# A change to a kernel

A Trainium2 kernel in raw Bass. Each change is traced through the code before it is run; then its result is given, and at the end why.

## The inputs

From the reference program:

~~~python
kernel_name = 'mk_lm_tower_d1_tok_ids512_r4_1aec15'
~~~

The reference program's inputs, by name, type and shape:

~~~text
x: int32 [8, 256]
fside_BSS_pre_trace: float32 [8, 256, 256]
fside_BSS_post_trace: float32 [8, 256, 256]
fside_BSS_attention: float32 [8, 256, 256]
L0_tok_latent_pre_weight: float32 [1, 256, 256]
L0_tok_latent_post_weight: float32 [1, 256, 256]
L0_tok_latent_pre_tau_s: float32 [1, 256, 256]
L0_tok_latent_post_tau_s: float32 [1, 256, 256]
L0_tok_v_w: float32 [128, 256]
L0_tok_v_b: float32 [128]
L0_attn_W_qkvb: float32 [1544, 128]
L0_attn_W_o: float32 [128, 512]
L0_attn_ln_g: float32 [128]
L0_attn_ln_b: float32 [128]
L0_ffn_and_w1: float32 [160, 160]
L0_ffn_and_b1: float32 [160]
L0_ffn_and_w2: float32 [160, 160]
L0_ffn_and_b2: float32 [160]
L0_ffn_or_w1: float32 [160, 160]
L0_ffn_or_b1: float32 [160]
L0_ffn_or_w2: float32 [160, 160]
L0_ffn_or_b2: float32 [160]
L0_ffn_xor_w1: float32 [160, 160]
L0_ffn_xor_b1: float32 [160]
L0_ffn_xor_w2: float32 [160, 160]
L0_ffn_xor_b2: float32 [160]
~~~

## The kernel

This version passes the check below. Parts that the changes do not touch are left out, as marked.

~~~python
from contextlib import ExitStack
import numpy as np
import concourse.bass as bass
from concourse import mybir
F32 = mybir.dt.float32
BF16 = mybir.dt.bfloat16
I32 = mybir.dt.int32
ALU = mybir.AluOpType
ACT = mybir.ActivationFunctionType
AX_X = mybir.AxisListType.X
P = 128
STEPS = 8
NEUR = 256
E = 128
HEADS, DH = 8, 64
NT = STEPS * NEUR // P
NPT = P // STEPS
HALVES = NEUR // P
SB = 2
CH = STEPS // SB
FEAT = 2 * 2 * DH
XW = 2 * DH + 2
QW = 4
NQ = P // 32
COMP = 2 * HEADS * STEPS + 3 * HEADS
OFF_SUM, OFF_BETA = 2 * HEADS * STEPS, 2 * HEADS * STEPS + 2 * HEADS
GE = 160
SPLIT = 3
FLAG0 = 5 * SPLIT
ROWS = FLAG0 + 3 * SPLIT * SPLIT
OPS = 3
GIN = OPS * ROWS
HC = GE + 1
DT = 0.001
EPS = 1e-5
ROUND = 12582912.0
C_ID, C_M16, C_M4, C_CAUS, C_RAMP, C_IOTA, C_PART = 0, 128, 144, 148, 212, 276, 292
C_ALL = 294
PAIRS = NT // 2
GROUPS = NT // 4
DVE_ADDS = (0, 2)
TWO_PAIRS = 50
def av(t, off, *dims, parts=P, p0=0):
    a = t[:]
    step = a.ap[0][0]
    return bass.AP(a.tensor, a.offset + p0 * step + off, [[step, parts]] + [list(d) for d in dims])
def build(nc, spk_rows, spk_cols, pre, post, att, wpre, wpost, tpre, tpost, vwT, vb, wqkvT, woT, lng, lnb,
          w1, consts, out):
    ctx = ExitStack()
    with ctx:
        def sb(name, shape, dt=F32):
            return ctx.enter_context(nc.sbuf_tensor(name, shape, dt))
        def sem(name):
            return ctx.enter_context(nc.semaphore(name))
        cst = sb("cst", [P, C_ALL])
        X = sb("X", [P, 2, 2 * HEADS * XW])
# ... lines 57 to 64 left out
        F = sb("F", [P, 2, 2 * HEADS * FEAT])
        FT = sb("FT", [P, HEADS, 2, 2, P])
# ... lines 67 to 78 left out
        hT = sb("hT", [P, 2, 512])
        h_st = sb("h_st", [P, 2, 512])
        x_st = sb("x_st", [P, 2, 512])
        hb_tok = sb("hb_tok", [P, NT * E])
        x_tok = sb("x_tok", [P, NT * E])
        xT = sb("xT", [P, NT * E])
        stat = sb("stat", [P, 4, 6])
        mv = sb("mv", [P, 2, 4, 2])
        veps = sb("veps", [P, 2, 4])
# ... lines 88 to 104 left out
        wt = sb("wt", [P, 2, 2, HEADS * STEPS])
        wexp = X[:].rearrange("p u w -> p (u w)")[:, 0:4 * HEADS * P].rearrange("p (w u h t) -> p w u h t", w=2, u=2,
                                                                               h=HEADS)
        F_flat = F[:].rearrange("p u w -> p (u w)")
        vs = F_flat[:, 0:2048].rearrange("p (w u n) -> p w u n", w=2, u=2)
        oT = F_flat[:, 2048:4096].rearrange("p (w u c t) -> p w u c t", w=2, u=2, c=4)
        junk = F_flat[:, 4096:4096 + 4 * HC].rearrange("p (n e) -> p n e", e=HC)
        z_all = FT_flat[:, 0:NT * E]
        h2_all = FT_flat[:, NT * E:2 * NT * E]
        xa = sb("xa", [P, 2 * E])
        xn = sb("xn", [P, 2 * E])
        bits = sb("bits", [P, 2 * 64])
        top = sb("top", [P, 8])
        rem = sb("rem", [P, 8])
        nib = sb("nib", [P, 2, 4])
        flag = sb("flag", [P, 2, 3])
        Ub = sb("Ub", [P, 2, ROWS], BF16)
        om = sb("om", [P, 2, OPS])
        no = sb("no", [P, 2, OPS])
        U = sb("U", [P, 2, 2, OPS, ROWS], BF16)
        UT = sb("UT", [GIN, 2, 2, P], BF16)
        ident_b = sb("ident_b", [P, P], BF16)
        w2c = sb("w2c", [P, 2, HC])
        w1b = sb("w1b", [GIN, 3 * HC], BF16)
        w1s = sb("w1s", [GIN, 3 * HC])
        opm = sb("opm", [P, 4, 3])
        anyop = sb("anyop", [P, 4])
        act2 = sb("act2", [P, 4])
        y = sb("y", [P, 8])
        res = sb("res", [P, 8])
        hot = sb("hot", [P, 8 * 16])
        comp_d = nc.dram_tensor("comp_scratch", (NT * P, COMP), F32, kind="Internal").ap()
        w_d = nc.dram_tensor("w_scratch", (NT * P, HEADS * STEPS), F32, kind="Internal").ap()
        pqk = ctx.enter_context(nc.psum_tensor("pqk", [P, 1024], F32))
        pv = ctx.enter_context(nc.psum_tensor("pv", [P, 512], F32))
        ptr = ctx.enter_context(nc.psum_tensor("ptr", [P, 2, 512], F32))
        pgr = ctx.enter_context(nc.psum_tensor("pgr", [P, 2, 512], F32))
        pms = ctx.enter_context(nc.psum_tensor("pms", [P, 512], F32))
        ident = cst[:, C_ID:C_ID + P]
        pback = [pms, pv]
        phid = [pqk[:, 0:512], pqk[:, 512:1024]]
        s_cst, s_tau, s_wgt, s_spk, s_w = (sem(n) for n in (
            "consts_in", "taus_in", "latent_weights_in", "spikes_in", "weights_in"))
        s_trace = [sem(f"trace_in{k}") for k in range(CH)]
        s_exp = sem("latent_exp_done")
        s_lat = sem("latents_ready")
        s_dve = sem("vector_step")
        s_prod, s_pre, s_dpost = sem("pool_products"), sem("pre_trace_ready"), sem("post_trace_decayed")
        s_anew, s_atr, s_aev = sem("attention_new"), sem("attention_transposed"), sem("attention_evacuated")
        s_hmm, s_hev, s_htr, s_htok = sem("h_product"), sem("h_evacuated"), sem("h_transposed"), sem("h_in_tokens")
        s_var, s_rstd, s_hb = sem("variance_ready"), sem("rstd_ready"), sem("h_plus_bias_ready")
        s_x, s_xtr, s_xT = sem("x_ready"), sem("x_transposed"), sem("xT_ready")
        s_xs, s_qk, s_v = sem("x_staged"), sem("qk_product"), sem("v_product")
        s_relu, s_bev = sem("relu_done"), sem("beta_evacuated")
        s_f, s_ftr, s_fev = sem("features_ready"), sem("features_transposed"), sem("features_evacuated")
        s_gram, s_comp = sem("gram_ready"), sem("blocks_ready")
        s_cout = [sem("blocks_stored0"), sem("blocks_stored1")]
        s_cused, s_idb = sem("blocks_read"), sem("identity_rounded")
        s_w2 = sem("second_layer_evacuated")
        s_split, s_w1 = sem("weight_split_step"), sem("weights_split")
        s_scale, s_gstep, s_gn = sem("solve_scales_ready"), sem("pool_solve_step"), sem("gn_ready")
        s_cin, s_wc, s_wout = sem("blocks_loaded"), sem("mix_weights_solved"), sem("mix_weights_stored")
        s_wt = [sem("mix_weights_loaded0"), sem("mix_weights_loaded1")]
        s_xv = [sem("x_loaded0"), sem("x_loaded1")]
        s_vp, s_vev = sem("values_projected"), sem("values_evacuated")
        s_wexp = sem("mix_weights_expanded")
        s_oT, s_oTs, s_y, s_xa = sem("out_product"), sem("out_evacuated"), sem("wo_product"), sem("residual_added")
        s_bvar, s_brstd = sem("back_variance"), sem("back_rstd")
        s_u, s_ut, s_uts = sem("mlp_in_ready"), sem("mlp_in_transposed"), sem("mlp_in_evacuated")
        s_hid, s_mlp = sem("hidden_ready"), sem("hidden_used")
        s_hot, s_res, s_out = sem("one_hot_added"), sem("result_ready"), sem("result_stored")
        s_settled = sem("wait_carried")
        block = ctx.enter_context(nc.Block())
        def settled(eng):
            eng.sem_inc(s_settled, 1)
        def store_tile(eng, t):
            eng.dma_start(out[:, t * NPT:(t + 1) * NPT, :].rearrange("t i e -> i t e"),
                          z_all[:, t * E:(t + 1) * E]).then_inc(s_out, 16)
        @block.sync
        def _(sp):
            for credit_of, n in ((s_anew, 4), (s_atr, 2), (s_aev, 2), (s_v, 2),
                                 (s_relu, 1), (s_bev, 1), (s_f, 32), (s_ftr, 16), (s_fev, 2), (s_comp, 2),
                                 (s_cout[0], 16), (s_cout[1], 16),
                                 (s_oT, 3), (s_y, 3), (s_oTs, 2), (s_wexp, 3), (s_xa, 2), (s_hid, 3), (s_vev, 1), (s_u, 1), (s_ut, 2),
                                 (s_uts, 2), (s_mlp, 2)):
                sp.sem_inc(credit_of, n)
            sp.dma_start(lat[:, 2, :], tpre.rearrange("(f p) j -> p f j", p=P)).then_inc(s_tau, 16)
            sp.dma_start(lat[:, 3, :], tpost.rearrange("(f p) j -> p f j", p=P)).then_inc(s_tau, 16)
            sp.dma_start(lat[:, 0, :], wpre.rearrange("(f p) j -> p f j", p=P)).then_inc(s_wgt, 16)
            sp.dma_start(lat[:, 1, :], wpost.rearrange("(f p) j -> p f j", p=P)).then_inc(s_wgt, 16)
            with sp.Fori(0, HALVES) as hf:
                for k in range(CH):
                    sp.wait_ge(s_anew, hf * CH + k + 1)
                    settled(sp)
                    for n, src in enumerate((pre, post, att)):
                        sp.dma_start(trace[k][n].rearrange("p (b j) -> p b j", b=SB),
                                     src[SB * k:SB * k + SB, bass.ds(hf * P, P), :].rearrange("b p j -> p b j")
                                     ).then_inc(s_trace[k], 16)
            def store_blocks(t, u):
                sp.wait_ge(s_comp, t + (1 + 2))
                settled(sp)
                sp.wait_ge(s_bev, t + (1 + 1))
                settled(sp)
                sp.dma_start(comp_d[bass.ds(t * P, P), :], comp[:, u, :]).then_inc(s_cout[u], 16)
            def by_neuron(dram, hf):
                return dram[hf * (NT * P // 2):(hf + 1) * (NT * P // 2), :].rearrange("(p s) c -> p (s c)", s=STEPS)
            def store_tiles(t0, t1):
                with sp.Fori(0, (t1 - t0) // 2) as m:
                    for u in range(2):
                        store_blocks(m * 2 + (t0 + u), u)
            def load_half(hf):
                for u in range(2):
                    sp.wait_ge(s_cout[u], hf * 64 + (64 + 16))
                if hf:
                    sp.wait_ge(s_cused, hf)
                sp.dma_start(cc[:], by_neuron(comp_d, hf)).then_inc(s_cin, 16)
            def store_mix_weights(hf):
                sp.wait_ge(s_wc, hf + 1)
                sp.dma_start(by_neuron(w_d, hf), wc[:]).then_inc(s_wout, 16)
                sp.wait_ge(s_wout, 16 * (hf + 1))
            def load_weights(p, w):
                sp.wait_ge(s_wexp, p * 2 + 1)
                settled(sp)
                for u in range(2):
                    sp.dma_start(wt[:, w, u, :], w_d[bass.ds((p * 2 + u) * P, P), :]).then_inc(s_wt[w], 16)
            def load_x(p, w):
                if p >= 2:
                    sp.wait_ge(s_vp, 2 * (p - 1))
                sp.dma_start(xv[:, w].rearrange("p u t -> p (u t)"),
                             av(xT, p * 2 * P, [1, 2 * P])).then_inc(s_xv[w], 16)
            def store(b):
                sp.wait_ge(s_res, b + 1)
                for t in range(4 * b, 4 * b + (2 if b == PAIRS // 2 - 1 else 4)):
                    store_tile(sp, t)
            store_tiles(0, NT // 2)
            load_half(0)
            store_tiles(NT // 2, NT - 2)
            store_mix_weights(0)
            for p in range(2):
                load_weights(p, p)
                load_x(p, p)
            store_blocks(NT - 2, 0)
            store_blocks(NT - 1, 1)
            load_half(1)
            for p in range(2, PAIRS):
                if p == PAIRS // 2:
                    store_mix_weights(1)
                load_weights(p, p % 2)
                load_x(p, p % 2)
                if p == PAIRS - 2:
                    store(0)
            for b in range(1, PAIRS // 2):
                store(b)
            sp.wait_ge(s_out, 16 * NT)
        @block.gpsimd
        def _(pool):
            pool.dma_start(spk_i, spk_rows.partition_broadcast(P)).then_inc(s_spk, 16)
            pool.dma_start(col_i[:], spk_cols.rearrange("(f p) b -> p f b", p=P)).then_inc(s_spk, 16)
            pool.dma_start(cst[:], consts).then_inc(s_cst, 16)
            pool.wait_ge(s_lat, 1)
            def decay(c, between=None):
                hf, k = divmod(c, CH)
                u = c % 2
                pool.wait_ge(s_trace[k], hf * 48 + 48)
                if c >= 2:
                    pool.wait_ge(s_anew, c + 3)
                nc.gpsimd.tensor_tensor(dec_post[u].rearrange("p (b j) -> p b j", b=SB),
                                        trace[k][1].rearrange("p (b j) -> p b j", b=SB),
                                        av(lat, hf * NEUR + 3 * 512, [0, SB], [1, NEUR]),
                                        ALU.mult).then_inc(s_dpost, 1)
                nc.gpsimd.tensor_tensor(new_pre[u].rearrange("p (b j) -> p b j", b=SB),
                                        trace[k][0].rearrange("p (b j) -> p b j", b=SB),
                                        av(lat, hf * NEUR + 2 * 512, [0, SB], [1, NEUR]), ALU.mult)
                nc.gpsimd.tensor_tensor(inc_pre[u].rearrange("p (b j) -> p b j", b=SB),
                                        av(spk_f, SB * k * NEUR, [NEUR, SB], [1, NEUR]),
                                        av(lat, hf * NEUR, [0, SB], [1, NEUR]), ALU.mult).then_inc(s_prod, 1)
                if between:
                    between()
                if c not in DVE_ADDS:
                    pool.wait_ge(s_prod, c + 1)
                    nc.gpsimd.tensor_tensor(new_pre[u], new_pre[u], inc_pre[u], ALU.add).then_inc(s_pre, 1)
            def h_rstd(g):
                pool.wait_ge(s_var, g + 1)
                nc.gpsimd.tensor_tensor(rstd[:, g % 2, :], veps[:, g % 2, :], mhalf[:], ALU.pow).then_inc(s_rstd, 1)
            def h_bias(g):
                nc.gpsimd.tensor_tensor(av(hb_tok, g * 512, [E, 4], [1, E]),
                                        h_st[:, g % 2, :].rearrange("p (t e) -> p t e", e=E),
                                        av(bet, 0, [0, 4], [1, E]), ALU.add).then_inc(s_hb, 1)
            for c in range(2 * CH - 2):
                decay(c)
            decay(2 * CH - 2, lambda: h_rstd(0))
            decay(2 * CH - 1)
            pool.wait_ge(s_w, 16 * 7)
            h_bias(0)
            for g in range(1, GROUPS):
                h_rstd(g)
                h_bias(g)
            for n in range(SPLIT - 1):
                nc.gpsimd.tensor_copy(w1b[:], w1s[:]).then_inc(s_split, 1)
                pool.wait_ge(s_split, 3 * n + 1)
                nc.gpsimd.tensor_tensor(w1b[:], w1b[:], av(cst, C_PART + n, [0, 3 * HC], parts=GIN),
                                        ALU.mult).then_inc(s_split, 1)
                pool.wait_ge(s_split, 3 * n + 2)
                nc.gpsimd.tensor_tensor(w1s[:], w1s[:], w1b[:], ALU.subtract).then_inc(s_split, 1)
                pool.wait_ge(s_split, 3 * n + 3)
            nc.gpsimd.tensor_copy(w1b[:], w1s[:]).then_inc(s_w1, 1)
            def form_gn(hf):
                pool.wait_ge(s_scale, hf + 1)
                gv = gn[:].rearrange("p (t h s) -> p t h s", t=STEPS, h=HEADS)
                nc.gpsimd.tensor_tensor(gv, av(cc, 0, [1, STEPS], [16, HEADS], [COMP, STEPS]),
                                        av(rsum, 0, [0, STEPS], [2, HEADS], [2 * HEADS, STEPS]),
                                        ALU.mult).then_inc(s_gstep, 1)
                pool.wait_ge(s_gstep, hf + 1)
                nc.gpsimd.tensor_tensor(gv, gv, av(bk, 0, [HEADS, STEPS], [1, HEADS], [0, STEPS]),
                                        ALU.mult).then_inc(s_gn, 1)
            def expand(p, w, u):
                if u == 0:
                    pool.wait_ge(s_wt[w], (p - w) * 16 + 32)
                    pool.wait_ge(s_oT, p * 2 + 1)
                nc.gpsimd.tensor_tensor(wexp[:, w, u].rearrange("p h (i t) -> p h i t", t=STEPS),
                                        av(wt, (2 * w + u) * 64, [STEPS, HEADS], [0, NPT], [1, STEPS]),
                                        av(cst, C_M16, [0, HEADS], [1, NPT], [0, STEPS]),
                                        ALU.mult).then_inc(s_wexp, 1)
            def power(p, n):
                pool.wait_ge(s_bvar, p * 2 + (n + 1))
                nc.gpsimd.tensor_tensor(rstd[:, n, 0:2], veps[:, n, 0:2], mhalf[:, 0:2], ALU.pow).then_inc(s_brstd, 1)
            def serve(p, w, between=None):
                power(p, 0)
                power(p, 1)
                if between is not None:
                    form_gn(between)
                expand(p + 2, w, 0)
                expand(p + 2, w, 1)
            def add_h2(b):
                pool.wait_ge(s_hot, b + 1)
                settled(pool)
                zb = av(z_all, b * 4 * E, [1, 4 * E])
                nc.gpsimd.tensor_tensor(zb, zb, av(h2_all, b * 4 * E, [1, 4 * E]), ALU.add).then_inc(s_res, 1)
            form_gn(0)
            pool.wait_ge(s_f, 32 + 16 * NT)
            for p in range(2):
                expand(p, p, 0)
                expand(p, p, 1)
            serve(0, 0, between=1)
            serve(1, 1)
            with pool.Fori(0, PAIRS // 2 - 2) as m:
                for w in range(2):
                    serve(m * 2 + (w + 2), w)
                add_h2(m)
            for p in range(PAIRS - 2, PAIRS):
                power(p, 0)
                power(p, 1)
            add_h2(PAIRS // 2 - 2)
        @block.scalar
        def _(act):
            act.wait_ge(s_tau, 32)
            nc.scalar.activation(lat[:, 2:4, :], lat[:, 2:4, :], ACT.Exp, scale=-1.0).then_inc(s_exp, 1)
            act.wait_ge(s_exp, 1)
            nc.scalar.activation(lat[:, 2:4, :], lat[:, 2:4, :], ACT.Exp, scale=-DT).then_inc(s_exp, 1)
            act.wait_ge(s_wgt, 32)
            nc.scalar.activation(lat[:, 0:2, :], lat[:, 0:2, :], ACT.Exp).then_inc(s_exp, 1)
            act.dma_start(vw[:], vwT.rearrange("(c p) e -> p c e", p=P)).then_inc(s_w, 16)
            act.dma_start(vbias[:], vb).then_inc(s_w, 16)
            act.dma_start(wqkv[:], wqkvT).then_inc(s_w, 16)
            act.dma_start(wo[:], woT.rearrange("(c p) e -> p c e", p=P)).then_inc(s_w, 16)
            act.dma_start(gam[:], lng.partition_broadcast(P)).then_inc(s_w, 16)
            act.dma_start(bet[:], lnb.partition_broadcast(P)).then_inc(s_w, 16)
            act.dma_start(w1s[:], w1).then_inc(s_w, 16)
            def evacuate_attention(c):
                hf, k = divmod(c, CH)
                act.wait_ge(s_atr, c + (1 + 2))
                for b in range(SB):
                    last = nc.scalar.activation(
                        av(attT, hf * (P * STEPS) + SB * k + b, [NEUR * STEPS, 2], [STEPS, P]),
                        ptr[:, c % 2, b * NEUR:(b + 1) * NEUR].rearrange("p (c i) -> p c i", c=2), ACT.Copy)
                last.then_inc(s_aev, 1)
            def evacuate_h(g):
                act.wait_ge(s_hmm, g + 1)
                if g >= 2:
                    act.wait_ge(s_htr, g - 1)
                nc.scalar.activation(hT[:, g % 2, :], pgr[:, g % 2, :], ACT.Identity,
                                     bias=vbias[:]).then_inc(s_hev, 1)
            def keep_x(g):
                act.wait_ge(s_x, g + 1)
                nc.scalar.activation(av(x_tok, g * 512, [1, 512]), x_st[:, g % 2, :], ACT.Copy)
                act.wait_ge(s_xtr, g + 1)
                nc.scalar.activation(av(xT, g * 512, [1, 512]), pms[:], ACT.Copy).then_inc(s_xT, 1)
                act.wait_ge(s_xT, g + 1)
            def stage(t, u):
                act.wait_ge(s_v, t + 1)
                nc.scalar.activation(xs[:, u, :], av(xT, t * P, [1, P]), ACT.Copy).then_inc(s_xs, 1)
            def evacuate_qkv(t, u):
                xv = X[:, u, :].rearrange("p (j w) -> p j w", w=XW)
                qk = pqk[:].rearrange("p (j d) -> p j d", d=DH)
                act.wait_ge(s_qk, t + 1)
                act.wait_ge(s_f, t * 16 + 16)
                for first, sign in ((2, 1.0), (2 + DH, -1.0)):
                    for js in (slice(0, HEADS), slice(HEADS, 2 * HEADS)):
                        nc.scalar.activation(xv[:, js, first:first + DH], qk[:, js], ACT.Relu, scale=sign)
                        yield
                nc.scalar.activation(xv[:, :, 0:2], qk[:, :, DH - 2:DH], ACT.Relu, scale=-1.0).then_inc(s_relu, 1)
                yield
                act.wait_ge(s_v, t + (1 + 2))
                act.wait_ge(s_cout[u], (t - u) * 8 + 16)
                nc.scalar.activation(comp[:, u, OFF_BETA:COMP], pms[:, 0:HEADS], ACT.Exp,
                                     scale=-1.0).then_inc(s_bev, 1)
                yield
            def evacuate_tile(t, u, last=False):
                qkv = evacuate_qkv(t + 1, 1 - u)
                evacuate_features(t, heads=range(1))
                some(qkv, 2)
                evacuate_features(t, qkv, range(1, 4))
                evacuate_features(t, heads=range(4, 5))
                if not last:
                    stage(t + 2, u)
                evacuate_features(t, heads=range(5, 7))
                some(qkv, 1)
                evacuate_features(t, heads=range(7, HEADS))
            def evacuate_features(t, between=iter(()), heads=range(HEADS)):
                for h in heads:
                    act.wait_ge(s_ftr, t * 8 + (16 + h + 1))
                    nc.scalar.activation(FT[:, h].rearrange("p r q t -> p (r q t)"), ptr[:, h % 2, :],
                                         ACT.Copy).then_inc(s_fev, 1)
                    next(between, None)
            def some(steps, n):
                for _ in range(n):
                    next(steps)
            for c in range(CH):
                evacuate_attention(c)
            act.wait_ge(s_w, 16 * 7)
            evacuate_h(0)
            evacuate_attention(CH)
            evacuate_h(1)
            evacuate_attention(CH + 1)
            keep_x(0)
            stage(0, 0)
            stage(1, 1)
            evacuate_attention(CH + 2)
            qkv = evacuate_qkv(0, 0)
            some(qkv, 5)
            evacuate_attention(CH + 3)
            keep_x(1)
            qkv_1 = evacuate_qkv(1, 1)
            some(qkv_1, 2)
            evacuate_h(2)
            some(qkv, 1)
            some(qkv_1, 1)
            evacuate_features(0, qkv_1, range(2))
            stage(2, 0)
            evacuate_features(0, heads=range(2, 4))
            evacuate_h(3)
            evacuate_features(0, heads=range(4, 6))
            some(qkv_1, 1)
            evacuate_features(0, heads=range(6, HEADS))
            keep_x(2)
            qkv = evacuate_qkv(2, 0)
            evacuate_features(1, qkv, range(5))
            evacuate_features(1, heads=range(5, 6))
            some(qkv, 1)
            stage(3, 1)
            evacuate_features(1, heads=range(6, 7))
            keep_x(3)
            evacuate_features(1, heads=range(7, HEADS))
            with act.Fori(0, NT // 2 - 2) as m:
                t0 = m * 2
                for u in range(2):
                    evacuate_tile(t0 + (u + 2), u)
            evacuate_tile(NT - 2, 0, last=True)
            evacuate_features(NT - 1)
            def evacuate_out(p, w):
                for u in range(2):
                    act.wait_ge(s_oT, p * 2 + (u + 1 + 3))
                    act.wait_ge(s_y, p * 2 + 1)
                    nc.scalar.activation(oT[:, w, u].rearrange("p c t -> p (c t)"), ptr[:, u, :],
                                         ACT.Copy).then_inc(s_oTs, 1)
            def evacuate_values(p, w):
                act.wait_ge(s_oT, p * 2 + 1)
                for u in range(2):
                    act.wait_ge(s_vp, p * 2 + (u + 1))
                    nc.scalar.activation(vs[:, w, u, :], pgr[:, u, :], ACT.Copy).then_inc(s_vev, 1)
            def evacuate_mlp_in(p, w):
                act.wait_ge(s_ut, p + (1 + 2))
                act.wait_ge(s_hid, p * 2 + 1)
                nc.scalar.activation(UT[:, w].rearrange("k u t -> k (u t)"), pback[w][0:GIN, 2 * P:4 * P],
                                     ACT.Copy).then_inc(s_uts, 1)
                for u in range(2):
                    act.wait_ge(s_hid, p * 2 + (u + 1 + 3))
                    nc.scalar.activation(w2c[:, u, :], phid[u][:, 2 * HC:3 * HC], ACT.Copy).then_inc(s_w2, 1)
            evacuate_values(0, 0)
            evacuate_out(0, 0)
            evacuate_values(1, 1)
            with act.Fori(0, PAIRS // 2 - 1) as m:
                for w in range(2):
                    evacuate_out(m * 2 + (w + 1), 1 - w)
                    evacuate_values(m * 2 + (w + 2), w)
                    evacuate_mlp_in(m * 2 + w, w)
            evacuate_out(PAIRS - 1, 1)
            evacuate_mlp_in(PAIRS - 2, 0)
            evacuate_mlp_in(PAIRS - 1, 1)
            act.wait_ge(s_res, PAIRS // 2)
            for t in range(NT - 2, NT):
                store_tile(act, t)
        @block.vector
        def _(dve):
            count = [0, 0]
            def step(ins):
                ins.then_inc(s_dve, 1)
                count[1] += 1
                return count[0] + count[1]
            def link(ins, meanwhile=iter(())):
                done = step(ins)
                next(meanwhile, None)
                dve.wait_ge(s_dve, done)
            nc.vector.memset(mhalf[:], -0.5)
            nc.vector.memset(Ub[:], 1.0)
            nc.vector.memset(nn[:], 0.0)
            link(nc.vector.memset(inv[:], 0.0))
            nc.vector.memset(av(inv, 0, [65, STEPS], [8, HEADS]), 1.0)
            dve.wait_ge(s_cst, 16)
            nc.vector.tensor_copy(ident_b[:], ident).then_inc(s_idb, 1)
            dve.wait_ge(s_spk, 32)
            nc.vector.tensor_copy(spk_f, spk_i)
            nc.vector.tensor_scalar(spk_m, spk_i, 0.0, None, ALU.not_equal)
            nc.vector.tensor_copy(col_f[:], col_i[:])
            nc.vector.tensor_scalar(col_m[:], col_i[:], 0.0, None, ALU.not_equal)
            dve.wait_ge(s_exp, 3)
            link(nc.vector.tensor_scalar(lat[:, 0:2, :], lat[:, 0:2, :], DT, None, ALU.mult))
            nc.vector.memset(rstd[:], 0.0).then_inc(s_lat, 1)
            def form_attention(c, between=None):
                hf, k = divmod(c, CH)
                u = c % 2
                def halves(out_, in0, col, in1, in0_fixed=None, op=ALU.add):
                    for b in range(SB):
                        js = slice(b * NEUR, (b + 1) * NEUR)
                        last = nc.vector.scalar_tensor_tensor(
                            out_[:, js], in0_fixed if in0_fixed is not None else in0[:, js],
                            av(col, hf * STEPS + SB * k + b, [1, 1]), in1[:, js], ALU.mult, op)
                    return last
                dve.wait_ge(s_dpost, c + 1)
                link(halves(new_post, None, col_f, dec_post[u], av(lat, hf * NEUR + 512, [1, NEUR])))
                link(nc.vector.tensor_tensor(mix, new_post, spk_m[:, SB * k * NEUR:SB * (k + 1) * NEUR], ALU.mult))
                if c in DVE_ADDS:
                    dve.wait_ge(s_prod, c + 1)
                    link(nc.vector.tensor_tensor(new_pre[u], new_pre[u], inc_pre[u], ALU.add))
                else:
                    dve.wait_ge(s_pre, c + 1 - sum(n < c for n in DVE_ADDS))
                link(halves(mix, new_pre[u], col_m, mix))
                if between:
                    between()
                dve.wait_ge(s_trace[k], hf * 48 + 48)
                link(nc.vector.scalar_tensor_tensor(new_post, mix, 1.0, trace[k][2], ALU.subtract, ALU.mult))
                dve.wait_ge(s_atr, c + 1)
                link(halves(anew[u], new_pre[u], col_m, new_post, op=ALU.subtract))
                nc.vector.tensor_scalar(anew[u], anew[u], -0.5, 1.5, ALU.max, ALU.min).then_inc(s_anew, 1)
            def h_statistics(g):
                u = g % 2
                dve.wait_ge(s_htr, g + 1)
                if g >= 2:
                    dve.wait_ge(s_hb, g - 1)
                nc.vector.tensor_copy(h_st[:, u, :], pms[:])
                for t in range(4):
                    last = nc.vector.bn_stats(stat[:, t, :], pms[:, t * E:(t + 1) * E])
                last.then_inc(s_htok, 1)
                dve.wait_ge(s_htok, g + 1)
                for t in range(4):
                    last = nc.vector.bn_aggr(mv[:, u, t, :], stat[:, t, :])
                link(last)
                nc.vector.tensor_scalar(veps[:, u, :], mv[:, u, :, 1], EPS, None, ALU.add).then_inc(s_var, 1)
            def h_normalise(g):
                u = g % 2
                dve.wait_ge(s_rstd, g + 1)
                if g >= 2:
                    dve.wait_ge(s_xT, g - 1)
                for t in range(4):
                    last = nc.vector.tensor_scalar(x_st[:, u, t * E:(t + 1) * E], h_st[:, u, t * E:(t + 1) * E],
                                                   mv[:, u, t, 0:1], rstd[:, u, t:t + 1], ALU.subtract, ALU.mult)
                last.then_inc(s_x, 1)
            for c in range(CH + 1):
                form_attention(c)
            form_attention(CH + 1, lambda: h_statistics(0))
            h_normalise(0)
            form_attention(CH + 2)
            h_statistics(1)
            form_attention(CH + 3)
            h_normalise(1)
            def features(t, u, js=range(2 * HEADS)):
                dve.wait_ge(s_relu, t + (1 + 1))
                dve.wait_ge(s_ftr, t * 8 + 8)
                dve.wait_ge(s_cout[u], (t - u) * 8 + 16)
                for j in js:
                    base = u * 2 * HEADS * XW + j * XW
                    nc.vector.scalar_tensor_tensor(
                        F[:, u, j * FEAT:(j + 1) * FEAT].rearrange("p (r d) -> p r d", r=2),
                        av(X, base + 2, [0, 2], [1, 2 * DH]), 1.0, av(X, base, [1, 2], [1, 2 * DH]),
                        ALU.mult, ALU.mult,
                        accum_out=comp[:, u, OFF_SUM + j:OFF_SUM + j + 1]).then_inc(s_f, 1)
            def blocks(t, u):
                dve.wait_ge(s_comp, t + 2)
                dve.wait_ge(s_gram, t + 1)
                link(nc.vector.tensor_tensor(gmask[:].rearrange("p (j i t) -> p j i t", i=QW, t=STEPS),
                                             pgr[:, u, :].rearrange("p (j i t) -> p j i t", i=QW, t=STEPS),
                                             av(cst, C_M4, [0, 2 * HEADS], [1, QW], [0, STEPS]), ALU.mult))
                nc.vector.tensor_reduce(comp[:, u, 0:OFF_SUM].rearrange("p (j t) -> p j t", t=STEPS),
                                        av(gmask, 0, [32, 2 * HEADS], [1, STEPS], [STEPS, QW]), AX_X,
                                        ALU.add).then_inc(s_comp, 1)
            T3 = STEPS * HEADS
            def solve_setup(hf):
                if hf:
                    dve.wait_ge(s_wc, hf)
                dve.wait_ge(s_cin, hf * 16 + 16)
                ccv = cc[:].rearrange("p (s c) -> p s c", c=COMP)
                nc.vector.reciprocal(rsum[:], ccv[:, :, OFF_SUM:OFF_BETA])
                link(nc.vector.tensor_scalar(beta[:], ccv[:, :, OFF_BETA:COMP], 1.0, None, ALU.add))
                rk = av(rsum, 0, [0, STEPS], [2, HEADS], [2 * HEADS, STEPS])
                an_v = an[:].rearrange("p (t h s) -> p t h s", t=STEPS, h=HEADS)
                link(nc.vector.reciprocal(beta[:], beta[:]))
                nc.vector.tensor_tensor(bk[:], beta[:], av(rsum, 0, [2 * HEADS, STEPS], [2, HEADS]),
                                        ALU.mult).then_inc(s_scale, 1)
                link(nc.vector.tensor_tensor(an_v, av(cc, 8, [1, STEPS], [16, HEADS], [COMP, STEPS]), rk, ALU.mult))
                link(nc.vector.tensor_tensor(an_v, an_v, av(rsum, 1, [2 * HEADS, STEPS], [2, HEADS], [0, STEPS]),
                                             ALU.mult))
# ... lines 626 to 633 left out
            def products(b, coef, t, n):
                return nc.vector.tensor_tensor(av(prod, b * 512, [n * n, HEADS], [n, n], [1, n]),
                                               av(inv, 0, [8, HEADS], [1, n], [T3, n]),
                                               av(coef, t * T3, [8, HEADS], [0, n], [1, n]), ALU.mult)
            def row(dst, b, t, n, negate):
                return nc.vector.tensor_reduce(av(dst, t * T3, [8, HEADS], [1, n]),
                                               av(prod, b * 512, [n * n, HEADS], [n, n], [1, n]), AX_X, ALU.add,
                                               negate=negate)
            def solve_rows(t):
                products(0, gn, t, t)
                link(products(1, an, t - 1, t))
                row(inv, 0, t, t, True)
                link(row(nn, 1, t - 1, t, False))
            def solve_end(hf):
                if hf:
                    dve.wait_ge(s_wout, 16 * hf)
                link(products(1, an, STEPS - 1, STEPS))
                link(row(nn, 1, STEPS - 1, STEPS, False))
                link(nc.vector.tensor_tensor(nn[:].rearrange("p (a u) -> p a u", u=STEPS),
                                             nn[:].rearrange("p (a u) -> p a u", u=STEPS),
                                             av(den, 0, [1, STEPS * HEADS], [0, STEPS]), ALU.mult))
                nc.vector.tensor_tensor(wc[:].rearrange("p (u h t) -> p u h t", u=STEPS, h=HEADS),
                                        av(nn, 0, [1, STEPS], [8, HEADS], [T3, STEPS]),
                                        av(beta, 0, [HEADS, STEPS], [1, HEADS], [0, STEPS]),
                                        ALU.mult).then_inc(s_wc, 1)
            def looped(passes, links):
                assert count[1] - before == links, count[1] - before
                count[:] = [0, before + passes * links]
            HT = NT // 2
# ... lines 663 to 693 left out
            def w2v(t):
                return t.rearrange("p (u e) -> p u e", u=2)
            def stats(src, n, meanwhile):
                for u in range(2):
                    last = nc.vector.bn_stats(stat[:, u, :], src[:, u * E:(u + 1) * E])
                link(last, meanwhile if n else iter(()))
                settled(dve)
                for u in range(2):
                    last = nc.vector.bn_aggr(mv[:, n, u, :], stat[:, u, :])
                link(last, meanwhile if n else iter(()))
                nc.vector.tensor_scalar(veps[:, n, 0:2], mv[:, n, 0:2, 1], EPS, None, ALU.add).then_inc(s_bvar, 1)
            def second_layer(p, w):
                dve.wait_ge(s_mlp, p * 2 + 2)
                for u in range(2):
                    dve.wait_ge(s_w2, p * 2 + (u + 1))
                    for r in range(2):
                        n = u * 2 + r
                        last = nc.vector.scalar_tensor_tensor(
                            junk[:, n, :], phid[u][:, r * HC:(r + 1) * HC], 0.0, w2c[:, u, :], ALU.max, ALU.mult,
                            accum_out=y[:, w * 4 + n:w * 4 + n + 1])
                        if r:
                            last.then_inc(s_mlp, 1)
                        yield
# ... lines 717 to 757 left out
            def some(steps, n):
                for _ in range(n):
                    next(steps, None)
            def put(col, n, src):
                stride = 5 if col < FLAG0 else 3
                return nc.vector.tensor_copy(av(Ub, col, [ROWS, 2], [stride, SPLIT], [1, n]), src)
# ... lines 764 to 824 left out
            def back(p, w, batch=iter(())):
                def others():
                    yield from second_layer(p - 1, 1 - w)
                    yield from batch
                two_norms(p, w, others())
# ... lines 830 to 850 left out
        def _(pe):
            mm, tr = nc.tensor.matmul, nc.tensor.transpose
            pe.wait_ge(s_cst, 16)
            def transpose_attention(c):
                pe.wait_ge(s_anew, c + (1 + 4))
                pe.wait_ge(s_aev, c + 1)
                for n in range(4):
                    last = tr(ptr[:, c % 2, n * P:(n + 1) * P], anew[c % 2][:, n * P:(n + 1) * P], ident)
                last.then_inc(s_atr, 1)
            def h_product(g):
                pe.wait_ge(s_aev, 2 + CH * (1 + g // 2))
                if g >= 2:
                    pe.wait_ge(s_hev, g - 1)
                for c in range(2):
                    last = mm(pgr[:, g % 2, :], vw[:, c, :], av(attT, g * 512 + c * NEUR * STEPS, [1, 512]),
                              start=(c == 0), stop=(c == 1))
                last.then_inc(s_hmm, 1)
            def h_transpose(g, betas=0):
                pe.wait_ge(s_hev, g + 1)
                if g:
                    pe.wait_ge(s_xT, g)
                if betas:
                    pe.wait_ge(s_bev, betas + 1)
                for t in range(4):
                    last = tr(pms[:, t * P:(t + 1) * P], hT[:, g % 2, t * P:(t + 1) * P], ident)
                last.then_inc(s_htr, 1)
            def x_transpose(g, betas=0):
                pe.wait_ge(s_x, g + 1)
                if betas:
                    pe.wait_ge(s_bev, betas + 1)
                for t in range(4):
                    last = tr(pms[:, t * P:(t + 1) * P], x_st[:, g % 2, t * P:(t + 1) * P], ident)
                last.then_inc(s_xtr, 1)
            def project_qk(t, u):
                pe.wait_ge(s_xs, t + 1)
                pe.wait_ge(s_relu, t + 1)
                for n in range(2):
                    last = mm(pqk[:, n * 512:(n + 1) * 512], xs[:, u, :], wqkv[:, n * 512:(n + 1) * 512],
                              start=True, stop=True)
                last.then_inc(s_qk, 1)
            def project_beta(t, u):
                pe.wait_ge(s_bev, t + 1)
                mm(pms[:, 0:HEADS], xs[:, u, :], wqkv[:, 1536:1544], start=True, stop=True).then_inc(s_v, 1)
            def gram(t, u, h):
                pe.wait_ge(s_fev, t * 8 + (h + 1 + 2))
                if h == 0:
                    pe.wait_ge(s_comp, t + 1)
                for g in range(NQ):
                    for r in range(2):
                        last = mm(pgr[32 * g:32 * g + 32, u, h * 64:(h + 1) * 64], FT[:, h, r, 0, 32 * g:32 * g + 32],
                                  av(FT, h * 512 + r * 256 + 32 * g, [P, 2], [1, 32]), start=(r == 0), stop=(r == 1))
                if h == HEADS - 1:
                    last.then_inc(s_gram, 1)
            def transpose_head(t, u, h):
                pe.wait_ge(s_f, t * 16 + (32 + 2 * h + 2))
                pe.wait_ge(s_fev, t * 8 + (h + 1))
                for r in range(2):
                    for q in range(2):
                        src = (2 * h + q) * FEAT + r * 2 * DH
                        last = tr(ptr[:, h % 2, (2 * r + q) * P:(2 * r + q + 1) * P], F[:, u, src:src + P], ident)
                last.then_inc(s_ftr, 1)
            def head(t, u, h):
                transpose_head(t, u, h)
                gram(t, u, h - 1)
            def front(t, u):
                transpose_head(t, u, 0)
                project_qk(t + 1, 1 - u)
                project_beta(t + 1, 1 - u)
                gram(t - 1, 1 - u, HEADS - 1)
                for h in range(1, HEADS):
                    head(t, u, h)
            for c in range(CH):
                transpose_attention(c)
            pe.wait_ge(s_w, 16 * 7)
            h_product(0)
            h_transpose(0)
            transpose_attention(CH)
            h_product(1)
            transpose_attention(CH + 1)
            x_transpose(0)
            h_transpose(1)
            transpose_attention(CH + 2)
            project_qk(0, 0)
            transpose_attention(CH + 3)
            x_transpose(1)
            project_qk(1, 1)
            h_product(2)
            transpose_head(0, 0, 0)
            pe.wait_ge(s_xT, 2)
            project_beta(0, 0)
            h_transpose(2, 1)
            for h in range(1, HEADS):
                head(0, 0, h)
                if h == 2:
                    h_product(3)
                if h == 5:
                    pe.wait_ge(s_htok, 3)
                    project_beta(1, 1)
                if h == 7:
                    x_transpose(2, 2)
            transpose_head(1, 1, 0)
            project_qk(2, 0)
            gram(0, 0, HEADS - 1)
            for h in range(1, HEADS):
                head(1, 1, h)
                if h == 1:
                    h_transpose(3)
                if h == 4:
                    pe.wait_ge(s_htok, 4)
                    project_beta(2, 0)
                if h == 6:
                    x_transpose(3, 3)
            pe.wait_ge(s_xT, GROUPS)
            with pe.Fori(0, NT // 2 - 2) as m:
                for u in range(2):
                    front(m * 2 + (u + 2), u)
            front(NT - 2, 0)
            transpose_head(NT - 1, 1, 0)
            gram(NT - 2, 0, HEADS - 1)
            for h in range(1, HEADS):
                head(NT - 1, 1, h)
            gram(NT - 1, 1, HEADS - 1)
            def project_values(p, w):
                pe.wait_ge(s_xv[w], (p - w) * 8 + 16)
                for u in range(2):
                    pe.wait_ge(s_vev, p * 2 + u)
                    mm(pgr[:, u, :], xv[:, w, u, :], wqkv[:, 1024:1536], start=True, stop=True).then_inc(s_vp, 1)
            def mix_values(p, w):
                for u in range(2):
                    pe.wait_ge(s_wexp, p * 2 + (u + 1 + 3))
                    pe.wait_ge(s_vev, p * 2 + (u + 1 + 1))
                    pe.wait_ge(s_oTs, p * 2 + (u + 1))
                    for h in range(HEADS):
                        p0 = DH * (h % 2)
                        last = mm(ptr[p0:p0 + DH, u, (h // 2) * P:(h // 2 + 1) * P],
                                  vs[:, w, u, h * DH:(h + 1) * DH], wexp[:, w, u, h, :], start=True, stop=True)
                    last.then_inc(s_oT, 1)
                pe.wait_ge(s_xa, p + 1)
                pe.wait_ge(s_uts, p + 1)
                for u in range(2):
                    pe.wait_ge(s_oTs, p * 2 + (u + 1 + 2))
                    for c in range(4):
                        last = mm(pback[w][:, u * P:(u + 1) * P], oT[:, w, u, c, :], wo[:, c, :], start=(c == 0),
                                  stop=(c == 3))
                    last.then_inc(s_y, 1)
            def first_layer(p, w):
                pe.wait_ge(s_u, p + 2)
                for u in range(2):
                    last = mm(pback[w][0:GIN, (2 + u) * P:(3 + u) * P], U[:, w, u].rearrange("p o k -> p (o k)"),
                              ident_b[:], start=True, stop=True)
                last.then_inc(s_ut, 1)
                pe.wait_ge(s_uts, p + (1 + 2))
                for u in range(2):
                    pe.wait_ge(s_mlp, p * 2 + (u + 1))
                    mm(phid[u][:, 0:3 * HC], UT[:, w, u, :], w1b[:], start=True, stop=True).then_inc(s_hid, 1)
            pe.wait_ge(s_idb, 1)
            pe.wait_ge(s_w1, 1)
            pe.wait_ge(s_xv[0], 16)
            for u in range(2):
# ... lines 1010 to 1021 left out
def weight_part():
    return np.concatenate([np.repeat(np.arange(SPLIT), 5), np.tile(np.repeat(np.arange(SPLIT), 3), SPLIT)])
def constants():
# ... lines 1025 to 1031 left out
    for n in range(SPLIT - 1):
        c[0:GIN, C_PART + n] = np.tile(weight_part(), OPS) > n
    c[:, C_RAMP:C_RAMP + 64] = np.tile(16 - np.arange(16), 4)
    c[:, C_IOTA:C_IOTA + 16] = np.arange(16)
    return c
def kernel(**inputs):
# ... lines 1038 to 1051 left out
    w1 = np.concatenate([np.tile(w1[:, 0:5], (1, SPLIT, 1, 1)), np.tile(w1[:, 5:8], (1, SPLIT * SPLIT, 1, 1))], 1)
# ... lines 1053 to 1063 left out
    args = [nc.dram_tensor(k, v.shape, mybir.dt.from_np(v.dtype), kind="ExternalInput").ap()
            for k, v in arrays.items()]
    out = nc.dram_tensor("out", (STEPS, NEUR, E), F32, kind="ExternalOutput").ap()
# ... lines 1067 to 1069 left out
~~~

## The check

Each version is built for the chip and then run in the instruction-level simulator with its race detector on. The run must end, and the outputs must be finite and agree with the reference within bounds. A version can fail by a data race, a semaphore race, a deadlock, NaN or inf, wrong values, a read of memory that it has not written, or a refusal by the build. The simulator fills memory that was never written with NaN and refuses most reads of bytes that still belong to an earlier tile.

## Change 1, to the kernel above

~~~diff
--- before.py
+++ after.py
@@ -151,7 +151,8 @@
         s_dve = sem("vector_step")
         s_prod, s_pre, s_dpost = sem("pool_products"), sem("pre_trace_ready"), sem("post_trace_decayed")
         s_anew, s_atr, s_aev = sem("attention_new"), sem("attention_transposed"), sem("attention_evacuated")
-        s_hmm, s_hev, s_htr, s_htok = sem("h_product"), sem("h_evacuated"), sem("h_transposed"), sem("h_in_tokens")
+        s_hmm, s_hev, s_htr, s_htok = sem("h_product"), sem("h_evacuated"), sem("h_transposed"), sem("h_statistics_taken")
+        s_hst = sem("h_in_tokens")
         s_var, s_rstd, s_hb = sem("variance_ready"), sem("rstd_ready"), sem("h_plus_bias_ready")
         s_x, s_xtr, s_xT = sem("x_ready"), sem("x_transposed"), sem("xT_ready")
         s_xs, s_qk, s_v = sem("x_staged"), sem("qk_product"), sem("v_product")
@@ -287,6 +288,7 @@
                 pool.wait_ge(s_var, g + 1)
                 nc.gpsimd.tensor_tensor(rstd[:, g % 2, :], veps[:, g % 2, :], mhalf[:], ALU.pow).then_inc(s_rstd, 1)
             def h_bias(g):
+                pool.wait_ge(s_hst, g + 1)
                 nc.gpsimd.tensor_tensor(av(hb_tok, g * 512, [E, 4], [1, E]),
                                         h_st[:, g % 2, :].rearrange("p (t e) -> p t e", e=E),
                                         av(bet, 0, [0, 4], [1, E]), ALU.add).then_inc(s_hb, 1)
@@ -384,6 +386,12 @@
                     act.wait_ge(s_htr, g - 1)
                 nc.scalar.activation(hT[:, g % 2, :], pgr[:, g % 2, :], ACT.Identity,
                                      bias=vbias[:]).then_inc(s_hev, 1)
+            def keep_h(g):
+                act.wait_ge(s_htr, g + 1)
+                if g >= 2:
+                    act.wait_ge(s_hb, g - 1)
+                    act.wait_ge(s_x, g - 1)
+                nc.scalar.activation(h_st[:, g % 2, :], pms[:], ACT.Copy).then_inc(s_hst, 1)
             def keep_x(g):
                 act.wait_ge(s_x, g + 1)
                 nc.scalar.activation(av(x_tok, g * 512, [1, 512]), x_st[:, g % 2, :], ACT.Copy)
@@ -433,12 +441,14 @@
                 evacuate_attention(c)
             act.wait_ge(s_w, 16 * 7)
             evacuate_h(0)
+            keep_h(0)
             evacuate_attention(CH)
             evacuate_h(1)
             evacuate_attention(CH + 1)
             keep_x(0)
             stage(0, 0)
             stage(1, 1)
+            keep_h(1)
             evacuate_attention(CH + 2)
             qkv = evacuate_qkv(0, 0)
             some(qkv, 5)
@@ -449,7 +459,9 @@
             evacuate_h(2)
             some(qkv, 1)
             some(qkv_1, 1)
-            evacuate_features(0, qkv_1, range(2))
+            evacuate_features(0, qkv_1, range(1))
+            keep_h(2)
+            evacuate_features(0, qkv_1, range(1, 2))
             stage(2, 0)
             evacuate_features(0, heads=range(2, 4))
             evacuate_h(3)
@@ -458,7 +470,9 @@
             evacuate_features(0, heads=range(6, HEADS))
             keep_x(2)
             qkv = evacuate_qkv(2, 0)
-            evacuate_features(1, qkv, range(5))
+            evacuate_features(1, qkv, range(2))
+            keep_h(3)
+            evacuate_features(1, qkv, range(2, 5))
             evacuate_features(1, heads=range(5, 6))
             some(qkv, 1)
             stage(3, 1)
@@ -558,12 +572,9 @@
                 nc.vector.tensor_scalar(anew[u], anew[u], -0.5, 1.5, ALU.max, ALU.min).then_inc(s_anew, 1)
             def h_statistics(g):
                 u = g % 2
-                dve.wait_ge(s_htr, g + 1)
-                if g >= 2:
-                    dve.wait_ge(s_hb, g - 1)
-                nc.vector.tensor_copy(h_st[:, u, :], pms[:])
+                dve.wait_ge(s_hst, g + 1)
                 for t in range(4):
-                    last = nc.vector.bn_stats(stat[:, t, :], pms[:, t * E:(t + 1) * E])
+                    last = nc.vector.bn_stats(stat[:, t, :], h_st[:, u, t * E:(t + 1) * E])
                 last.then_inc(s_htok, 1)
                 dve.wait_ge(s_htok, g + 1)
                 for t in range(4):
@@ -944,7 +955,7 @@
                 if h == 2:
                     h_product(3)
                 if h == 5:
-                    pe.wait_ge(s_htok, 3)
+                    pe.wait_ge(s_hst, 3)
                     project_beta(1, 1)
                 if h == 7:
                     x_transpose(2, 2)
@@ -956,7 +967,7 @@
                 if h == 1:
                     h_transpose(3)
                 if h == 4:
-                    pe.wait_ge(s_htok, 4)
+                    pe.wait_ge(s_hst, 4)
                     project_beta(2, 0)
                 if h == 6:
                     x_transpose(3, 3)
~~~

### Trace

1. Hunks in order.
- Adds semaphore `s_hst` and renames the label of `s_htok`.
- Pool `h_bias(g)` gains `pool.wait_ge(s_hst, g + 1)`.
- New ACT `keep_h(g)`: waits on `s_htr`, `s_hb`, `s_x`, copies bank `pms` into `h_st[:, g % 2, :]`, increments `s_hst`.
- `keep_h(0)` goes after `evacuate_h(0)`, `keep_h(1)` after `stage(1, 1)`.
- `keep_h(2)` and `keep_h(3)` split two `evacuate_features` calls.
- DVE `h_statistics` loses the `s_htr` wait, the `s_hb` wait and the copy. It waits on `s_hst` and runs `bn_stats` on `h_st`.
- Two PE waits before `project_beta` move from `s_htok` to `s_hst`.

2. Operands. `activation(h_st[...], pms[:], ACT.Copy)` is fp32 [128, 512] from PSUM to SBUF, the form `keep_x` uses for `xT`. The Trainium skill, "PSUM — Partial Sum Buffer", lists ScalarE as a reader of PSUM. `bn_stats` now takes an SBUF slice of 128 columns. No memory is added and one semaphore is. `h_st` slot `g % 2` is written by `keep_h(g)`, and both first readers wait on `s_hst >= g + 1`.

3. Generator counts. `evacuate_qkv` yields six times. For `qkv_1`: `some` 2, `some` 1, head 0, head 1, `some` 1, six in all as before. For tile 2: heads 0 to 1, heads 2 to 4, then `some(qkv, 1)`, also six.

4. Bank `pms`, read by `keep_h(g)`. The same page warns that two engines in one bank at once collide, reads included. Is each read fenced on both sides?
- Before: `s_htr >= g + 1` sits on the last transpose. Matmuls complete in order, so the bank is full.
- g = 0 and 1: the next PE write is `x_transpose(g)`, which waits `s_x >= g + 1`. `h_normalise(g)` increments it after `s_rstd`, which follows `s_var`, which follows `s_hst >= g + 1`. The chain holds.
- g = 2: the next write is `project_beta(1, 1)` behind `pe.wait_ge(s_hst, 3)`.
- g = 3: `project_beta(2, 0)` behind `pe.wait_ge(s_hst, 4)`.
- DVE no longer reads `pms` in `h_statistics`, so that pairing disappears.

5. Overwrites of `h_st`. `keep_h(2)` reuses slot 0, read by `bn_stats(0)`, `h_normalise(0)` and `h_bias(0)`. It waits `s_hb >= 1` and `s_x >= 1`. `s_x` comes from the last `h_normalise` instruction, and `bn_stats(0)` ended before `dve.wait_ge(s_htok, 1)`. `keep_h(3)` waits for 2 on both and frees slot 1 the same way. The removed DVE wait on `s_hb` also ordered `veps`? `h_rstd(g-2)` reads it, and `h_normalise(g-2)` waited on `s_rstd` already; besides, `s_hst >= g + 1` now implies `s_hb >= g - 1`.

6. Can `keep_h(0)` hang? It needs `s_htr >= 1`. PE runs `h_product(0)` on `s_aev >= 6` (credit 2 plus four evacuations, issued earlier on ACT), then `h_transpose(0)` on `s_hev >= 1`, just issued. It passes.

7. Can `keep_h(1)` hang? It needs `h_transpose(1)`, which waits `s_hev >= 2` and `s_xT >= 1`, both given earlier on ACT by `evacuate_h(1)` and `keep_x(0)`. On PE it follows `x_transpose(0)`, already required by `keep_x(0)`. The `stage` waits need `s_v` 1 and 2, met by the credit of 2. DVE `h_statistics(1)` follows `form_attention(6)`, whose `s_atr >= 7` is met by the credit and earlier transposes. No cycle forms.

8. Can `keep_h(2)` hang? It follows the evacuation of tile 0 head 0.
- `s_htr >= 3`: PE runs `transpose_head(0, 0, 0)`, `wait_ge(s_xT, 2)`, `project_beta(0, 0)`, then `h_transpose(2, 1)`, which needs `s_hev >= 3` and `s_bev >= 2`. ACT issued `keep_x(1)`, `evacuate_h(2)` and the sixth `qkv` step earlier.
- `s_hb >= 1`: Pool runs `h_bias(0)` after `decay(7)`, which needs `s_anew >= 10`, that is `form_attention(5)`, long done.
- `s_x >= 1` was met at `keep_x(0)`.
- PE's wait at h = 5 needs `keep_h(2)`, which depends on nothing later on PE.

9. Can `keep_h(3)` hang? It follows tile 1 heads 0 and 1. `h_transpose(3)` follows `head(1, 1, 1)`, whose `gram(1, 1, 0)` needs `s_fev >= 11`: credit 2, eight from tile 0, one from head 0. It needs `s_hev >= 4` and `s_xT >= 3`, issued earlier. `s_hb >= 2` needs `h_rstd(1)` on `s_var >= 2` and `s_hst >= 2`. All are met. The DVE placement of `h_statistics(2)` and `(3)` is in lines 663 to 693, left out. Their new condition adds only the evacuation of head 0 (tile 0) or heads 0 to 1 (tile 1) to the old `s_htr` condition. PE transposed those heads before `h_transpose`, so no DVE work beyond the old requirement is needed.

10. Semaphore meaning. `s_hst` has one incrementing engine, one increment per group, in order; waits for 1 to 4 each name one copy. `s_htok` is still incremented and waited by DVE alone. The added `s_x` waits name one increment each.

11. Orders carried by the removed `s_htok` waits on PE. They told PE that DVE had passed `h_statistics(2)` or `(3)`. What `project_beta` writes is `pms[:, 0:HEADS]`; its other reader is the previous Exp, covered by `pe.wait_ge(s_bev, t + 1)`, with `keep_x(g-1)` covered by the `s_xT` wait in `h_transpose`. It reads `xs`, covered in `project_qk` by `s_xs`. Later PE steps carry their own `s_f` and `s_comp` waits. Nothing printed leaned on the removed order.

12. Orders carried by the removed DVE wait on `s_htr`. The new wait implies it, since `keep_h` waited `s_htr >= g + 1` before copying. Pool now learns of `h_st` directly; formerly it came through `s_var`.

13. ACT neighbours. `keep_h(1)` follows `stage` copies from `xT` to `xs`, disjoint from `h_st`. `keep_h(2)` follows the Exp that reads `pms`; both only read on one engine, and PE's write between them is fenced by `s_bev >= 2` and `s_htr >= 3`. `keep_h(3)` sits between copies of `ptr` and Relu reads of `pqk`, other banks.

14. Values. The copy is fp32 to fp32, so `bn_stats` sees the numbers that stood in `pms`, and `h_normalise` and `h_bias` read the same `h_st`.

15. Weighing. No fault was found in the printed lines. The riskiest new access is `keep_h(2)`, reading `pms` between two PE writes while overwriting slot 0 of `h_st`. `pe.wait_ge(s_hst, 3)` closes the bank side, and `act.wait_ge(s_hb, g - 1)` with `act.wait_ge(s_x, g - 1)` close the slot side. The residual risk is in the omitted DVE schedule. The version is expected to pass.

Verdict before the run: it passes the check (chance of passing: 88 in 100).

### Result

The version passed the check.

## Why change 1 passed

A near version failed with a data race:

~~~text
PsumBankConflict: PSUM bank conflict (core 0): DVE READ(pms) and the earlier Activation READ(pms) both use PSUM bank 7, partitions 0-31, and nothing orders them: the earlier instruction is Activation instruction #20 and engine DVE is only synchronized with Activation instructions through #19.
Prior Instruction I-539 : ACT Activation wait:S[h_transposed]>=1 out=[dt.float32@h_st_set:[[1024, 128], [1, 512]]] in=[dt.float32@pms_set:[[512, 128], [1, 512]], 0, 1, 0] func=ActivationFunctionType.Copy  update:S[h_in_tokens]++1
Current Instruction I-1089 : DVE BNStats wait:S[h_transposed]>=1 out=[dt.float32@stat_set:[[24, 128], [1, 6]]] in=[dt.float32@pms_set:[[512, 128], [1, 128]]] 
~~~

From that version to this one:

~~~diff
--- before.py
+++ after.py
@@ -573,7 +573,7 @@
             def h_statistics(g):
                 u = g % 2
-                dve.wait_ge(s_htr, g + 1)
+                dve.wait_ge(s_hst, g + 1)
                 for t in range(4):
-                    last = nc.vector.bn_stats(stat[:, t, :], pms[:, t * E:(t + 1) * E])
+                    last = nc.vector.bn_stats(stat[:, t, :], h_st[:, u, t * E:(t + 1) * E])
                 last.then_inc(s_htok, 1)
                 dve.wait_ge(s_htok, g + 1)
@@ -585,5 +585,4 @@
                 u = g % 2
                 dve.wait_ge(s_rstd, g + 1)
-                dve.wait_ge(s_hst, g + 1)
                 if g >= 2:
                     dve.wait_ge(s_xT, g - 1)
@@ -957,5 +956,4 @@
                     h_product(3)
                 if h == 5:
-                    pe.wait_ge(s_htok, 3)
                     pe.wait_ge(s_hst, 3)
                     project_beta(1, 1)
@@ -970,5 +968,4 @@
                     h_transpose(3)
                 if h == 4:
-                    pe.wait_ge(s_htok, 4)
                     pe.wait_ge(s_hst, 4)
                     project_beta(2, 0)
~~~

The change could most easily have broken on `pms`, a single PSUM bank that `keep_h(g)` now reads from ScalarE. The deciding rule comes from the Trainium skill, "PSUM — Partial Sum Buffer": two engines in one bank and quadrant at once collide, reads against reads included. The message applies the same rule.

In the near version `h_statistics` still had `dve.wait_ge(s_htr, g + 1)` and ran `bn_stats` on `pms[:, t * E:(t + 1) * E]`. The message names the pair: I-539, the ACT copy of `pms` into `h_st`, and I-1089, the DVE BNStats on `pms`. Both wait only on `h_transposed >= 1`, so they may run together in bank 7. Before the change this pair could not arise, because the copy sat on DVE too; `keep_x(g)` read the bank only after `s_x` and `s_xtr`.

This version holds through `dve.wait_ge(s_hst, g + 1)` and `bn_stats` reading `h_st[:, u, t * E:(t + 1) * E]`, so `h_statistics` stays out of the bank. The same wait orders `h_normalise` behind the copy. TensorE's next writes are held by `pe.wait_ge(s_x, g + 1)` for g = 0 and 1, and by `pe.wait_ge(s_hst, 3)` and `pe.wait_ge(s_hst, 4)`. Behaviour on the chip: not run.

The trace in hindsight. The forecast was right. Step 4 decided it: it fenced each `keep_h` read of `pms` and noted that DVE had left the bank, the pairing on which the near version failed. Step 15 ranked `keep_h(2)` between two PE writes as riskiest instead.

Step 7 stands when recounted: `act.wait_ge(s_v, t + 1)` asks for 1 and 2, and the credit is 2. Step 8 also stands: before `keep_h(2)`, ACT has passed `keep_x(1)`, which needs `s_x >= 2` and so `form_attention(7)`. It leaves unnamed that `form_attention(5)` contains `h_statistics(0)`, which now depends on `keep_h(0)`, issued earlier on ACT. Step 9 is incomplete in "adds only the evacuation of head 0 (tile 0) or heads 0 to 1 (tile 1)": `next(between, None)` also puts Relu steps of `qkv_1` and `qkv` before `keep_h(2)` and `keep_h(3)`. Their waits ask for nothing later on PE, and the `s_f` counts they ask for are already needed by `transpose_head(0, 0, 0)` before `h_transpose(2, 1)` and by `head(1, 1, 1)` before `h_transpose(3)`, so its conclusion stands.

Steps 9 and 11 rested partly on the left-out DVE schedule; the pass settles that doubt for the simulator.

To carry over. When the evacuation of a PSUM bank moves from VectorE to ScalarE, list every reader left on that bank: a remaining VectorE read in the same quadrant must be ordered before or after the new copy, or be redirected to the SBUF copy, and TensorE's next write must be ordered, directly or through a chain of waits, after the last read on the new engine.
